# A change to a kernel

A Trainium2 kernel in raw Bass. Each change is traced through the code before it is run; then its result is given, and at the end why.

## The inputs

From the reference program:

~~~python
kernel_name = 'mk_adj_resnorm_d2_adj_r2_43e054'
_drawn_inputs = setup_inputs
def setup_inputs(seed: int=0):
    np.random.seed(seed)
    _w = jnp.asarray
    def _rec_inputs():
        import jax
        import jax.numpy as jnp
        _gk = jax.random.key(seed)
        x = -9.806e-05 + 1 * jax.random.normal(jax.random.fold_in(_gk, 1), (4096, 64), jnp.float32)
        _w = (1.0 + jnp.arange(4096, dtype=jnp.float32)) ** (-0.5)
        _w = _w / _w.mean()
        _pij = jnp.clip(0.00195312 * _w[:, None] * _w[None, :], 0.0, 1.0)
        _a = jax.random.uniform(jax.random.fold_in(_gk, 2), (4096, 4096)) < _pij
        adj = _a.astype(jnp.int32)
        return (x, adj)
    x, adj = _rec_inputs()
    def _L0_gnn_setup():
        import jax, jax.numpy as jnp
        import numpy as np
        ALPHA = 0.2
        NEG_BIG = -9000000000000000.0
        key = jax.random.key(seed)
        k1, k2, k3, k4, k5 = jax.random.split(key, 5)
        N, M, F_in, F_out = (4096, 4096, 64, 64)
        item_embs = jax.random.normal(k1, (N, F_in), dtype=jnp.float32)
        entity_embs = jax.random.normal(k2, (M, F_in), dtype=jnp.float32)
        adj = jax.random.randint(k3, (N, M), 0, 2, dtype=jnp.int32)
        W = jax.random.normal(k4, (F_in, F_out), dtype=jnp.float32)
        a = jax.random.normal(k5, (2 * F_out, 1), dtype=jnp.float32)
        return {'item_embs': item_embs, 'entity_embs': entity_embs, 'adj': adj, 'W': W, 'a': a}
    _L0_gnn_all = _L0_gnn_setup()
    _L0_gnn_in = {k: v for k, v in _L0_gnn_all.items() if k in ('entity_embs', 'W', 'a')}
    del _L0_gnn_all
    def _L1_gnn_setup():
        import jax, jax.numpy as jnp
        import numpy as np
        N = 4096
        F_IN = 64
        F_OUT = 64
        ALPHA = 0.2
        NEG_INF = -9000000000000000.0
        key = jax.random.key(seed)
        k1, k2, k3, k4 = jax.random.split(key, 4)
        h = jax.random.normal(k1, (N, F_IN), dtype=jnp.float32)
        adj = jax.random.randint(k2, (N, N), 0, 2, dtype=jnp.int32)
        W = jax.random.normal(k3, (F_OUT, F_IN), dtype=jnp.float32) * (1.0 / np.sqrt(F_IN))
        a = jax.random.normal(k4, (2 * F_OUT,), dtype=jnp.float32) * (1.0 / np.sqrt(2 * F_OUT))
        return {'h': h, 'adj': adj, 'W': W, 'a': a}
    _L1_gnn_all = _L1_gnn_setup()
    _L1_gnn_in = {k: v for k, v in _L1_gnn_all.items() if k in ('W', 'a')}
    del _L1_gnn_all
    return {'x': x, 'adj': adj, 'L0_gnn_entity_embs': _L0_gnn_in['entity_embs'], 'L0_gnn_W': _L0_gnn_in['W'], 'L0_gnn_a': _L0_gnn_in['a'], 'L1_gnn_W': _L1_gnn_in['W'], 'L1_gnn_a': _L1_gnn_in['a']}
def setup_inputs(seed=0):
    import zlib
    import numpy as np
    out = dict(_drawn_inputs(seed))
    spreads = {}
    factors = {}
    for name, (base, spread) in spreads.items():
        noise = np.random.default_rng([zlib.crc32(name.encode()), seed]).standard_normal(out[name].shape)
        drawn = base * np.exp(spread * noise) if base else spread * noise
        out[name] = jnp.asarray(drawn.astype(out[name].dtype))
    for name, factor in factors.items():
        out[name] = (out[name] * factor).astype(out[name].dtype)
    return out
~~~

## The kernel

This version passes the check below. Parts that the changes do not touch are left out, as marked.

~~~python
from contextlib import ExitStack
import concourse.bass as bass
from concourse import mybir
ALU = mybir.AluOpType
ACT = mybir.ActivationFunctionType
AX = mybir.AxisListType
F32 = mybir.dt.float32
BF16 = mybir.dt.bfloat16
I32 = mybir.dt.int32
U8 = mybir.dt.uint8
P = 128
SLOPE = 0.2
EPS = 1e-5
SHRINK = 2.0 ** -40
BIG = 2.0 ** 60
def two_attention_layers(nc, adj, eT, xT, w0T, a0, w1, w1T, a1, out):
    F, N = xT.shape
    T = N // P
    GT = 8
    G = T // GT
    GW = GT * P
    C = -(-N // 3)
    CHUNKS = [(c, min(c + C, N)) for c in range(0, N, C)]
    BANK = 512
# ... lines 25 to 30 stand in the diff
            return ctx.enter_context(nc.sbuf_tensor(name, shape, dt))
        def sem(name):
            return ctx.enter_context(nc.semaphore(name))
        absent = sb("absent", [P, 2 * GT, N], BF16)
        edges = sb("edges", [P, 3, C], I32)
        d_row = sb("d_row", [P, N], F32)
        s_row = sb("s_row", [P, 2, GW], F32)
        probs = sb("probs", [P, 2, GW], F32)
        nodes = sb("nodes", [P, T, VW], F32)
        entities = sb("entities", [P, T, VW], F32)
# ... lines 41 to 67 stand in the diff
        w0T_sb, w1_sb, w1T_sb = tmp_b[0:F, 0, :], tmp_b[0:F, 1, :], tmp_b[0:F, 3, :]
        a_sb = tmp_b[0:F, 2, 0:4].rearrange("f (l c) -> f l c", l=2)
        a_rep = tmp_a[0:F, 0:4, :].rearrange("f (l h) c -> f l (h c)", l=2)
        sum_rep = tmp_a[0:VW, 0:2, :].rearrange("f a b -> f (a b)")
# ... lines 72 to 78 stand in the diff
        misc = ctx.enter_context(nc.psum_tensor("misc", [P, 2, BANK], F32))
        eT_sb = absent[0:F, GT:GT + 2, :].rearrange("p a b -> p (a b)").bitcast(F32)
        xT_sb = absent[0:F, GT + 2:GT + 4, :].rearrange("p a b -> p (a b)").bitcast(F32)
        spare = probs[:, 0, :].bitcast(U8).rearrange("p (s c) -> p s c", s=2)
# ... lines 83 to 86 left out
        chunk_masked = sem("chunk_masked")
        consts_made = sem("consts_made")
        ones_made = sem("ones_made")
# ... lines 90 to 96 left out
        node_kept = sem("node_kept")
        sum_col_done = sem("sum_col_done")
        sum_rep_made = sem("sum_rep_made")
        sum_done = sem("sum_done")
        sum_kept = sem("sum_kept")
        cols_made = sem("cols_made")
# ... lines 103 to 114 stand in the diff
        used = sem("used")
        acc_kept = sem("acc_kept")
        acc_turned = sem("acc_turned")
        attended_made = sem("attended_made")
# ... lines 119 to 123 left out
        tiles_kept = sem("tiles_kept")
# ... lines 125 to 132 left out
        normed = sem("normed")
        stored = sem("stored")
        block = ctx.enter_context(nc.Block())
        def tiles_place(i):
            return (acc, misc)[i // 2 % 2][:, i % 2, 0:4 * VW].rearrange("p (t f) -> p t f", t=4)
        def turned_place(c):
            return misc[0:F, 0 if c < 6 else c - 6, :]
        def turned_sb(c):
            if c < 6:
                return d_row[0:F, c * BANK:(c + 1) * BANK]
            return s_row[0:F, 1, (c - 6) * BANK:(c - 5) * BANK]
        def node1_places(c):
            if c < 6:
                return misc[:, 1, :], misc[:, 0, 0:8]
            return work[0][:, (c - 6) * BANK:(c - 5) * BANK], acc[:, c - 6, 0:8]
# ... lines 148 to 150 left out
        def _(sp):
            for to, frm in ((w0T_sb, w0T), (a_sb[:, 0, :], a0), (w1_sb, w1), (a_sb[:, 1, :], a1),
                            (w1T_sb, w1T)):
                sp.dma_start(to, frm).then_inc(weights_in, 16)
            sp.dma_start(eT_sb, eT).then_inc(eT_in, 16)
            def load_tile(layer, t, first):
                for c, (a, b) in enumerate(CHUNKS):
                    if not first:
                        sp.wait_ge(chunk_masked, 3 * T * layer + 3 * t + c - 2)
                    sp.dma_start(edges[:, c, 0:b - a], adj[bass.ds(t * P, P), a:b]
# ... lines 161 to 163 left out
            with sp.Fori(1, T) as t:
                load_tile(0, t, False)
            with sp.Fori(0, T) as t:
                load_tile(1, t, False)
            for g in range(G):
                sp.wait_ge(normed, G + g + 1)
# ... lines 170 to 173 left out
        def _(pool):
            steps = [0]
            def mine(ins):
                steps[0] += 1
                ins.then_inc(pool_step, 1)
                pool.wait_ge(pool_step, steps[0])
# ... lines 180 to 186 stand in the diff
                if layer == 0:
# ... lines 188 to 194 stand in the diff
            def diagonal(layer, g):
                n = layer * G + g
                if n >= 2:
                    pool.wait_ge(scored, T * (n - 1))
# ... lines 199 to 206 stand in the diff
                width = F // 2
                while width > 1:
                    mine(pool.tensor_tensor(tmp_a[:, :, 0:width], rows[:, :, 0:width],
                                            rows[:, :, width:2 * width], ALU.add))
                    rows, width = tmp_a, width // 2
                mine(pool.tensor_tensor(stats[:, stat, :], rows[:, :, 0], rows[:, :, 1], ALU.add))
            def finish(layer, g):
                n = layer * G + g
                here = nodes[:, g * GT:(g + 1) * GT, 0:F]
                to = results[layer][:, g * GT:(g + 1) * GT, 0:F]
                pool.wait_ge(attended_made, n + 1)
                pool.wait_ge(sum_kept, layer + 1)
                mine(pool.tensor_tensor(
                    tmp_a[:, :, :], value_sum[:, 0:F].unsqueeze(1).to_broadcast([P, GT, F]),
                    wide(empty[:, n % 2, :]), ALU.mult))
                mine(pool.tensor_tensor(tmp_b[:, :, :], attended[:, :, 0:F], tmp_a[:, :, :], ALU.add))
                pool.wait_ge(den_made, 2 * (n + 1))
                mine(pool.tensor_tensor(tmp_a[:, :, :], tmp_b[:, :, :], wide(dens[:, 1, :]), ALU.mult))
                h, other = tmp_a, tmp_b
                if layer == 0:
                    mine(pool.tensor_tensor(tmp_b[:, :, :], tmp_a[:, :, :], here, ALU.add))
                    h, other = tmp_b, tmp_a
                pool.tensor_scalar(other[:, :, :], h[:, :, :], 0.0, None, ALU.min).then_inc(neg_made, 1)
                mine(pool.tensor_scalar(h[:, :, :], h[:, :, :], 0.0, -1.0, ALU.max, ALU.add))
                pool.wait_ge(neg_exped, n + 1)
                mine(pool.tensor_tensor(h[:, :, :], h[:, :, :], other[:, :, :], ALU.add))
                mine(pool.tensor_tensor(to, here, h[:, :, :], ALU.add))
                row_sums(to, 0)
                mine(pool.tensor_scalar(stats[:, 1, :], stats[:, 0, :], 1.0 / F, None, ALU.mult))
                mine(pool.tensor_tensor(to, to, wide(stats[:, 1, :]), ALU.subtract))
                mine(pool.tensor_tensor(tmp_b[:, :, :], to, to, ALU.mult))
                row_sums(tmp_b, 2)
# ... lines 239 to 252 stand in the diff
        @block.scalar
        def _(act):
            def mask_chunk(layer, t, k, c):
                a, b = CHUNKS[c]
                act.wait_ge(chunk_in[c], 16 * T * layer + 16 * (t + 1))
                nc.scalar.activation(absent[:, k, a:b], edges[:, c, 0:b - a],
# ... lines 259 to 265 stand in the diff
                               .rearrange("p a f -> p (a f)"))
                nc.scalar.activation(probs[:, slot, :], work[slot][:, :], ACT.Exp,
                                     bias=d_col[:, layer, bass.ds(jt, 1)]).then_inc(exped, 1)
            def keep_node1(c):
                tiles = slice(4 * c, 4 * c + 4)
                act.wait_ge(node_done, 8 + c + 1)
                d_all, got = node1_places(c)
                got = got.rearrange("p (t c) -> p t c", t=4)
                ins = nc.scalar.mul(d_row[:, c * BANK:(c + 1) * BANK], d_all, -SHRINK)
                if c >= 6:
# ... lines 276 to 299 stand in the diff
            def keep_acc(n):
                act.wait_ge(used, T * (n + 1))
                if n > 0:
                    act.wait_ge(normed, n)
                for b in range(2):
                    nc.scalar.copy(acc_sb[:, b * BANK:(b + 1) * BANK],
                                   acc[0:VW, b, :]).then_inc(acc_kept, 1)
            def keep_attended(n):
                act.wait_ge(acc_turned, n + 1)
                nc.scalar.copy(attended[:, :, :].rearrange("p (a k) f -> p a (k f)", a=2),
                               misc[:, :, 0:4 * VW]).then_inc(attended_made, 1)
# ... lines 311 to 315 left out
            def group(layer, g):
# ... lines 317 to 320 left out
                if incoming and nxt >= 2:
                    act.wait_ge(filled, T * (nxt - 1))
                def six(q, after):
                    for i in range(SIX):
                        exp_step(layer, g, q * SIX + i, i % 2, n > 0 or "start" not in after or i > 1)
# ... lines 326 to 335 left out
                if n == G - 1:
                    after = {at + 2: c for c, at in enumerate(TURN_AT)}
                    for q in range(1, LEAD // SIX):
# ... lines 339 to 341 left out
                    for jt in range(LEAD, T):
                        exp_step(layer, g, jt, jt % 2, True)
                        if jt in after:
                            keep_node1(after[jt])
                    return
                later = {}
                if g > 0:
                    later[3] = (lambda: exp_neg(layer, g - 1),)
                if g + 1 < G:
                    later[5] = (lambda: keep_spread(n + 1),)
# ... lines 352 to 370 stand in the diff
            mask_tile(0)
            with act.Fori(1, 3) as k:
                mask_tile(k)
            for k in range(3, 7):
                mask_tile(k)
                for i in range(4 * k - 12, 4 * k - 8):
                    keep_tiles(i)
            mask_tile(7)
            act.wait_ge(ones_made, 7)
# ... lines 380 to 386 stand in the diff
                keep_attended(layer * G + G - 1)
                exp_neg(layer, G - 1)
                if layer == 0:
                    keep_node1(6)
                    keep_node1(7)
                    keep_last_cols()
# ... lines 393 to 403 stand in the diff
                                  ALU.mult).then_inc(reps_made, 1)
            dve.wait_ge(consts_made, 1)
            for i in range(2):
                dve.tensor_copy(w_wide[:, i, 0:F], ident[0:F, 0:F])
            dve.wait_ge(weights_done, 1)
            for layer in range(2):
                dve.tensor_copy(w_rep[layer], misc[0:F, 0, layer * P:(layer + 1) * P])
            dve.tensor_copy(w_cols[:, 0:1], misc[0:F, 0, P:P + 1])
            dve.tensor_copy(w_cols[:, 1:2], misc[0:F, 0, 2 * P + 1:2 * P + 2])
            dve.tensor_copy(w_wide[:, 0, F:VW], misc[0:F, 0, 0:1])
            dve.tensor_copy(w_wide[:, 1, F:VW],
                            misc[0:F, 0, 2 * P:2 * P + 1]).then_inc(weights_kept, 1)
            dve.tensor_copy(turner[0:F, 0:F], w1T_sb).then_inc(row_turner_made, 1)
            dve.memset(turner[0:F, F:VW], 0.0).then_inc(row_turner_made, 1)
            dve.memset(turner[F:VW, 0:F], 0.0).then_inc(row_turner_made, 1)
# ... lines 419 to 476 stand in the diff
                dve.wait_ge(attended_made, n + 1)
                dve.scalar_tensor_tensor(out=dens[:, 0, :], in0=empty[:, n % 2, :], scalar=float(N),
                                         in1=attended[:, :, F], op0=ALU.mult,
                                         op1=ALU.add).then_inc(den_made, 1)
                dve.wait_ge(den_made, 2 * n + 1)
                dve.reciprocal(dens[:, 1, :], dens[:, 0, :]).then_inc(den_made, 1)
            def row_sums(layer, g, second):
                n = layer * G + g
                if not second:
                    dve.wait_ge(y_made, layer + 1)
                    dve.tensor_reduce(stats[:, 0, :], results[layer][:, g * GT:(g + 1) * GT, 0:F], AX.X,
                                      ALU.add).then_inc(mean_made, 1)
                else:
                    dve.wait_ge(square_made, layer + 1)
                    dve.tensor_reduce(stats[:, 2, :], tmp_a[:, :, :], AX.X,
# ... lines 492 to 495 left out
            def spread_sum(layer):
                dve.wait_ge(sum_col_done, layer + 1)
                dve.tensor_scalar(sum_rep, ones[0:VW, :], acc[0:VW, 0, 0:1], None,
                                  ALU.mult).then_inc(sum_rep_made, 1)
            finish_steps = [0]
            def mine(ins):
                finish_steps[0] += 1
                ins.then_inc(finish_step, 1)
                dve.wait_ge(finish_step, finish_steps[0])
            def wide(column, width=F):
                return column.unsqueeze(2).to_broadcast([P, GT, width])
            def finish_last(layer):
                n = layer * G + G - 1
                here = nodes[:, (G - 1) * GT:T, 0:F]
                to = results[layer][:, (G - 1) * GT:T, 0:F]
                all_alike = s_row[:, (n + 1) % 2, 0:GT * F].rearrange("p (k f) -> p k f", k=GT)
                mine(dve.tensor_tensor(
                    all_alike, value_sum[:, 0:F].unsqueeze(1).to_broadcast([P, GT, F]),
                    wide(empty[:, n % 2, :]), ALU.mult))
                denominator(layer, G - 1)
                mine(dve.tensor_tensor(tmp_b[:, :, :], attended[:, :, 0:F], all_alike, ALU.add))
                dve.wait_ge(den_made, 2 * (n + 1))
                mine(dve.tensor_tensor(tmp_a[:, :, :], tmp_b[:, :, :], wide(dens[:, 1, :]), ALU.mult))
                h, other = tmp_a, tmp_b
                if layer == 0:
                    mine(dve.tensor_tensor(tmp_b[:, :, :], tmp_a[:, :, :], here, ALU.add))
                    h, other = tmp_b, tmp_a
                dve.tensor_scalar(other[:, :, :], h[:, :, :], 0.0, None, ALU.min).then_inc(neg_made, 1)
                mine(dve.scalar_tensor_tensor(out=h[:, :, :], in0=h[:, :, :], scalar=0.0, in1=here,
                                              op0=ALU.max, op1=ALU.add))
                dve.wait_ge(neg_exped, n + 1)
                dve.scalar_tensor_tensor(out=to, in0=other[:, :, :], scalar=-1.0, in1=h[:, :, :],
# ... lines 528 to 530 left out
                mine(dve.tensor_scalar(stats[:, 1, :], stats[:, 0, :], 1.0 / F, None, ALU.mult))
                mine(dve.tensor_tensor(to, to, wide(stats[:, 1, :]), ALU.subtract))
                dve.tensor_tensor(tmp_a[:, :, :], to, to, ALU.mult).then_inc(square_made, 1)
                row_sums(layer, G - 1, True)
                dve.wait_ge(var_made, layer + 1)
                dve.tensor_scalar(stats[:, 3, :], stats[:, 2, :], 1.0 / F, EPS, ALU.mult,
                                  ALU.add).then_inc(spread_var_made, 1)
                dve.wait_ge(last_scale_made, layer + 1)
                dve.tensor_tensor(to, to, wide(stats[:, 1, :]), ALU.mult).then_inc(normed, 1)
            CUTS = [0, C, 5 * BANK, 6 * BANK, N]
            for layer in range(2):
                if layer == 0:
                    for c in range(N // BANK):
                        dve.wait_ge(node_done, c + 1)
                        dve.tensor_scalar(d_row[:, c * BANK:(c + 1) * BANK],
                                          work[c // 2 % 2][:, c % 2 * BANK:(c % 2 + 1) * BANK],
                                          -SHRINK, None, ALU.mult).then_inc(node_kept, 1)
                    dve.wait_ge(node_kept, 8)
                    for k in range(GT):
                        for c, (a, b) in enumerate(CHUNKS):
# ... lines 551 to 557 stand in the diff
                for g in range(G):
                    n = layer * G + g
                    dve.wait_ge(spread_kept, n + 1)
                    for jt in range(T):
# ... lines 562 to 573 stand in the diff
                                keep_turned(TURN_AT.index(jt))
                            if jt == T - 13:
                                dve.wait_ge(node_kept, 8 + 3)
                            if jt == T - 5:
                                dve.wait_ge(node_kept, 8 + 5)
                            if T - 13 <= jt:
                                piece, k = divmod(jt - (T - 13), GT)
                                lowest_of_piece(G, k, piece, CUTS[piece], CUTS[piece + 1])
                if layer == 0:
                    dve.wait_ge(node_kept, 8 + 6)
                    for k in range(5, GT):
                        lowest_of_piece(G, k, 1, CUTS[1], CUTS[2])
                finish_last(layer)
                if layer == 0:
                    keep_turned(6)
                    keep_turned(7)
                    for k in range(GT):
                        lowest_of_piece(G, k, 2, CUTS[2], CUTS[3], True)
                    dve.wait_ge(node_kept, 8 + 8)
                    for k in range(GT):
# ... lines 594 to 600 stand in the diff
            pe.wait_ge(ones_made, 5)
            pe.wait_ge(weights_in, 16 * 5)
            pe.wait_ge(reps_made, 2)
            for layer, w in ((0, w0T_sb), (1, w1_sb)):
                pe.matmul(misc[0:F, 0, layer * P:(layer + 1) * P], w, a_rep[:, layer, :],
                          start=True, stop=True)
            for layer, w in ((0, w0T_sb), (1, w1_sb)):
                last = pe.matmul(misc[0:F, 0, 2 * P + layer:2 * P + layer + 1], w,
                                 a_sb[:, layer, 0:1], start=True, stop=True)
            last.then_inc(weights_done, 1)
            pe.wait_ge(weights_kept, 1)
            pe.wait_ge(eT_in, 16)
            def entity_rows():
                for c in range(N // BANK):
                    if c >= 4:
                        pe.wait_ge(node_kept, c - 3)
                    pe.matmul(work[c // 2 % 2][:, c % 2 * BANK:(c % 2 + 1) * BANK], w_rep[0],
                              eT_sb[:, c * BANK:(c + 1) * BANK],
                              start=True, stop=True).then_inc(node_done, 1)
            def tiles():
                for i in range(16):
                    if i == 8:
                        pe.wait_ge(xT_in, 16)
                    if i >= 4:
                        pe.wait_ge(tiles_kept, i - 3)
                    for t in range(4):
                        at = (i % 8 * 4 + t) * P
                        last = pe.matmul(tiles_place(i)[:, t, :],
                                         (eT_sb, xT_sb)[i // 8][:, at:at + P],
                                         w_wide[:, i // 8, :], start=True, stop=True)
                    last.then_inc(tiles_done, 1)
            def turn_nodes(c):
                pe.wait_ge(normed, c // 2 + 1)
                if c == 0:
                    pe.wait_ge(consts_made, 1)
                if 0 < c < 7:
                    pe.wait_ge(node_kept, 8 + c)
                pe.wait_ge(attended_made, G - 1 if c < 6 else G)
                pe.wait_ge(lowest_made, G)
                for i in range(4):
                    last = pe.transpose(turned_place(c)[:, i * P:(i + 1) * P],
                                        nodes[:, 4 * c + i, 0:F], ident[:, :])
                last.then_inc(turned_done, 1)
            def node1(c):
                pe.wait_ge(turned_kept, c + 1)
                d_all, got = node1_places(c)
                last = pe.matmul(d_all, w_rep[1], turned_sb(c),
                                 start=True, stop=True)
                if c < 6:
                    last = node1_cols(c)
                last.then_inc(node_done, 1)
            def node1_cols(c):
                got = node1_places(c)[1]
                for i in range(4):
                    last = pe.matmul(got[:, 2 * i:2 * i + 2], turned_sb(c)[:, i * P:(i + 1) * P],
                                     w_cols[:, :], start=True, stop=True)
                return last
            def sum_values(layer):
                if layer == 0:
                    pe.wait_ge(tiles_kept, 16)
                else:
                    pe.wait_ge(node_kept, 8 + 9)
                pe.wait_ge(ones_made, 7)
                for t in range(T):
                    last = pe.matmul(acc[0:VW, 0, 0:1], values[layer][:, t, :], ones[:, 0:1],
                                     start=(t == 0), stop=(t == T - 1))
                last.then_inc(sum_col_done, 1)
            def spread_values(layer):
                pe.wait_ge(sum_rep_made, layer + 1)
                pe.wait_ge(row_turner_made, 4)
                pe.matmul(acc[:, 1, 0:VW], sum_rep,
                          ident[0:VW, 0:VW] if layer == 0 else turner[:, :],
                          start=True, stop=True).then_inc(sum_done, 1)
            def spread(n):
# ... lines 675 to 677 left out
                if n == G:
                    pe.wait_ge(node_kept, 8 + 9)
                for b in range(2):
                    last = pe.matmul(misc[:, b, :], ones[:, :],
# ... lines 682 to 719 stand in the diff
                for b in range(2):
                    if first and n > 0:
                        pe.wait_ge(acc_kept, 2 * n - 1 + b)
                    last = pe.matmul(acc[0:VW, b, :], values_now[:, slot, :],
                                     probs[:, slot, b * BANK:(b + 1) * BANK],
                                     start=first, stop=False, skip_group_check=True)
# ... lines 726 to 731 stand in the diff
                    if n < G:
                        last = pe.transpose(to, mine, ident[0:VW, 0:VW])
                    else:
                        last = pe.matmul(to, mine, turner[:, :], start=True, stop=True)
                last.then_inc(acc_turned, 1)
            def steps(n, a, b):
# ... lines 738 to 744 stand in the diff
                if layer == 0:
                    sum_values(layer)
                    spread_values(layer)
                    spread(0)
                else:
# ... lines 750 to 780 stand in the diff
                        if at in tasks:
# ... lines 782 to 789 stand in the diff
                        turn_nodes(c)
                    for c in (6, 7):
                        node1(c)
                    node1_cols(6)
                    node1_cols(7).then_inc(node_done, 1)
def kernel(x, adj, L0_gnn_entity_embs, L0_gnn_W, L0_gnn_a, L1_gnn_W, L1_gnn_a):
# ... lines 796 to 802 left out
    given = {
        "adj": _np.asarray(adj),
        "eT": e.T, "xT": x.T,
        "w0T": w0.T, "a0": _np.asarray(L0_gnn_a).reshape(2, -1).T,
        "w1": w1, "w1T": w1.T, "a1": _np.asarray(L1_gnn_a).reshape(2, -1).T,
# ... lines 808 to 817 left out
~~~

## The check

Each version is built for the chip and then run in the instruction-level simulator with its race detector on. The run must end, and the outputs must be finite and agree with the reference within bounds. A version can fail by a data race, a semaphore race, a deadlock, NaN or inf, wrong values, a read of memory that it has not written, or a refusal by the build. The simulator fills memory that was never written with NaN and refuses most reads of bytes that still belong to an earlier tile. The race detector takes semaphore waits and drains, with what follows from them, as order. Queue order serves between TensorE's matmuls and transposes, except in the row-tile case below; on another engine it does not order a compute instruction's write after an earlier compute instruction's read, whatever the distance. It also counts as data races, when nothing orders them, two engines on one PSUM bank and 32-partition quadrant, reads included; two matmuls from different row tiles of one tiling mode into one bank and quadrant; and two Pool instructions in which different Q7 cores both read or both write the same 16 partitions, the cores being counted from each operand's start partition. A wait on an engine's compute instruction covers its earlier compute instructions. Most reads of SBUF or PSUM bytes last written under another tensor's name are refused, padding included.

## Change 1, to the kernel above

~~~diff
--- before.py
+++ after.py
@@ -25,6 +25,8 @@
     VW = F + 1
     SIX = 6
     LEAD = 3 * GT
+    SEARCH = 27
+    PIECE = -(-N * GT // SEARCH)
     TURN_AT = (6, 10, 14, 18, 22, 26)
     with ExitStack() as ctx:
         def sb(name, shape, dt):
@@ -41,27 +43,25 @@
         values = [entities, nodes]
         results = [nodes, entities]
         values_now = sb("values_now", [P, 2, VW], F32)
-        unused = sb("unused", [P, C + C // 8], U8)
-        u_rows = sb("u_rows", [P, GW], BF16)
+        unused = sb("unused", [P, C], U8)
+        u_row = sb("u_row", [P, GW], F32)
         attended = sb("attended", [P, GT, VW], F32)
         tmp = sb("tmp", [P, 2, GT, F], F32)
         tmp_a, tmp_b = tmp[:, 0, :, :], tmp[:, 1, :, :]
-        acc_sb = tmp[0:VW, :, :, :].rearrange("p a k f -> p (a k f)")
+        tmp_flat = tmp[:, :, :, :].rearrange("p a k f -> p (a k f)")
+        acc_sb = tmp_flat[0:VW, :]
         ident = sb("ident", [P, P], F32)
-        ident_b = sb("ident_b", [P, P], BF16)
         minus_big = sb("minus_big", [P, P], BF16)
         ones = sb("ones", [P, P], F32)
-        pick = sb("pick", [P, P], BF16)
         value_sum = sb("value_sum", [P, VW], F32)
         d_col = sb("d_col", [P, 2, T], F32)
         nd8_col = sb("nd8_col", [P, 2, T], F32)
-        s_col = sb("s_col", [P, 2, T], F32)
-        s8_col = sb("s8_col", [P, 2, T], F32)
-        low = sb("low", [P, 4, GT], F32)
+        s_col = sb("s_col", [P, T], F32)
+        s8_col = sb("s8_col", [P, T], F32)
+        low = sb("low", [P, GT, 5], F32)
         lowest = sb("lowest", [P, GT], F32)
         empty = sb("empty", [P, 2, GT], F32)
-        guards = sb("guards", [P, 4, GT], F32)
-        u_parts = sb("u_parts", [P, GT, 3], BF16)
+        guards = sb("guards", [P, 3, GT], F32)
         dens = sb("dens", [P, 2, GT], F32)
         stats = sb("stats", [P, 4, GT], F32)
         half_neg = sb("half_neg", [P, GT], F32)
@@ -72,7 +72,7 @@
         w_rep = [tmp_b[0:F, 4:6, :].rearrange("f a b -> f (a b)"),
                  sb("w_rep", [F, P], F32)[:, :]]
         w_cols = sb("w_cols", [F, 2], F32)
-        w_wide = sb("w_wide", [F, 2, VW], F32)
+        w_wide = attended[0:F, 0:2, :]
         turner = sb("turner", [VW, VW], F32)
         work = [ctx.enter_context(nc.psum_tensor(f"work{i}", [P, GW], F32)) for i in range(2)]
         acc = ctx.enter_context(nc.psum_tensor("acc", [P, 2, BANK], F32))
@@ -103,12 +103,13 @@
         row_low = sem("row_low")
         lowest_made = sem("lowest_made")
         pool_step = sem("pool_step")
-        parts_made = sem("parts_made")
+        u_made = sem("u_made")
+        u_diag_made = sem("u_diag_made")
+        u_done = sem("u_done")
+        u_kept = sem("u_kept")
         diag_made = sem("diag_made")
         spread_done = sem("spread_done")
         spread_kept = sem("spread_kept")
-        rows_done = sem("rows_done")
-        rows_kept = sem("rows_kept")
         filled = sem("filled")
         scored = sem("scored")
         exped = sem("exped")
@@ -180,7 +181,6 @@
             mine(pool.memset(ident[:, :], 0.0))
             mine(pool.affine_select(out=ident[:, :], in_=ident[:, :], compare_op=ALU.not_equal,
                                     fill=1.0, base=0, pattern=[[-1, P]], channel_multiplier=1))
-            mine(pool.tensor_copy(ident_b[:, :], ident[:, :]))
             mine(pool.tensor_scalar(minus_big[:, :], ident[:, :], -BIG, None, ALU.mult))
             pool.memset(half_neg[:, :], -0.5).then_inc(consts_made, 1)
             def columns(layer):
@@ -188,7 +188,7 @@
                     pool.wait_ge(tiles_kept, 16)
                 else:
                     pool.wait_ge(node_kept, 8 + 9)
-                mine(pool.tensor_scalar(s8_col[:, layer, :], s_col[:, layer, :], 1 - SLOPE, None,
+                mine(pool.tensor_scalar(s8_col[:, :], s_col[:, :], 1 - SLOPE, None,
                                         ALU.mult))
                 pool.tensor_scalar(nd8_col[:, layer, :], d_col[:, layer, :], -(1 - SLOPE), None,
                                    ALU.mult).then_inc(cols_made, 1)
@@ -199,8 +199,16 @@
                 pool.tensor_tensor(
                     s_row[:, n % 2, :].rearrange("p (k q) -> p k q", k=GT),
                     ident[:, :].unsqueeze(1).to_broadcast([P, GT, P]),
-                    s8_col[:, layer, g * GT:(g + 1) * GT].unsqueeze(2).to_broadcast([P, GT, P]),
+                    s8_col[:, g * GT:(g + 1) * GT].unsqueeze(2).to_broadcast([P, GT, P]),
                     ALU.mult).then_inc(diag_made, 1)
+            def u_diagonal(n):
+                pool.wait_ge(u_made, n + 1)
+                pool.wait_ge(sum_done, n // G + 1)
+                pool.tensor_tensor(
+                    tmp_flat.rearrange("p (k q) -> p k q", k=GT),
+                    ident[:, :].unsqueeze(1).to_broadcast([P, GT, P]),
+                    guards[:, 2, :].unsqueeze(2).to_broadcast([P, GT, P]),
+                    ALU.mult).then_inc(u_diag_made, 1)
             def wide(column):
                 return column.unsqueeze(2).to_broadcast([P, GT, F])
             def row_sums(rows, stat):
@@ -239,14 +247,18 @@
                 mine(pool.tensor_scalar(stats[:, 3, :], stats[:, 2, :], 1.0 / F, EPS, ALU.mult, ALU.add))
                 mine(pool.tensor_tensor(stats[:, 1, :], stats[:, 3, :], half_neg[:, :], ALU.pow))
                 pool.tensor_tensor(to, to, wide(stats[:, 1, :]), ALU.mult).then_inc(normed, 1)
+                pool.wait_ge(normed, n + 1)
             for layer in range(2):
                 columns(layer)
                 diagonal(layer, 0)
+                u_diagonal(layer * G)
                 for g in range(G):
                     if g + 1 < G:
                         diagonal(layer, g + 1)
                     if g > 0:
                         finish(layer, g - 1)
+                    if g + 1 < G:
+                        u_diagonal(layer * G + g + 1)
                 pool.wait_ge(spread_var_made, layer + 1)
                 pool.tensor_tensor(stats[:, 1, :], stats[:, 3, :], half_neg[:, :],
                                    ALU.pow).then_inc(last_scale_made, 1)
@@ -259,7 +271,7 @@
                                      ACT.Relu, bias=1.0, scale=-1.0).then_inc(chunk_masked, 1)
             def exp_step(layer, g, jt, slot, wait_used):
                 n = layer * G + g
-                act.wait_ge(scored, n * T + jt + 1)
+                act.wait_ge(filled, n * T + jt + 1)
                 if wait_used:
                     act.wait_ge(used, n * T + jt - 1)
                 nc.scalar.copy(values_now[:, slot, :], values[layer][:, bass.ds(jt, 1), :]
@@ -276,24 +288,25 @@
                     ins.then_inc(node_kept, 1)
                     return
                 nc.scalar.copy(d_col[:, 1, tiles], got[:, :, 0])
-                nc.scalar.copy(s_col[:, 1, tiles], got[:, :, 1]).then_inc(node_kept, 1)
+                nc.scalar.copy(s_col[:, tiles], got[:, :, 1]).then_inc(node_kept, 1)
             def keep_last_cols():
                 act.wait_ge(node_done, 8 + 9)
                 for c in (6, 7):
                     tiles = slice(4 * c, 4 * c + 4)
                     got = node1_places(c)[1].rearrange("p (t c) -> p t c", t=4)
                     nc.scalar.copy(d_col[:, 1, tiles], got[:, :, 0])
-                    last = nc.scalar.copy(s_col[:, 1, tiles], got[:, :, 1])
+                    last = nc.scalar.copy(s_col[:, tiles], got[:, :, 1])
                 last.then_inc(node_kept, 1)
             def keep_spread(n):
                 act.wait_ge(spread_done, n + 1)
                 nc.scalar.copy(s_row[:, n % 2, :], misc[:, :, :].rearrange("p a b -> p (a b)")
                                ).then_inc(spread_kept, 1)
-            def keep_rows(n):
-                act.wait_ge(rows_done, n + 1)
-                at = 64 * (n % 2)
-                nc.scalar.copy(u_rows[at:at + 3, :], misc[0:3, :, :].rearrange("p a b -> p (a b)")
-                               ).then_inc(rows_kept, 1)
+            def keep_u(n):
+                act.wait_ge(u_done, n + 1)
+                if n > 0:
+                    act.wait_ge(scored, T * n)
+                nc.scalar.copy(u_row[:, :], misc[:, :, :].rearrange("p a b -> p (a b)")
+                               ).then_inc(u_kept, 1)
             def keep_sum(layer):
                 act.wait_ge(sum_done, layer + 1)
                 nc.scalar.copy(value_sum[:, :], acc[:, 1, 0:VW]).then_inc(sum_kept, 1)
@@ -352,19 +365,17 @@
                 six(1, later)
                 with act.Fori(2, GT // 2) as q:
                     six(q, {})
-                with act.Fori(LEAD // 2, T // 2 - 1) as q:
+                with act.Fori(LEAD // 2, T // 2) as q:
                     for i in range(2):
                         exp_step(layer, g, q * 2 + i, i, True)
-                exp_step(layer, g, T - 2, 0, True)
                 if g + 1 < G:
-                    keep_rows(n + 1)
-                exp_step(layer, g, T - 1, 1, True)
+                    keep_u(n + 1)
             def keep_tiles(i):
                 tiles = slice(i % 8 * 4, i % 8 * 4 + 4)
-                to, col = ((entities, d_col), (nodes, s_col))[i // 8]
+                to, col = ((entities, d_col[:, 0, :]), (nodes, s_col))[i // 8]
                 act.wait_ge(tiles_done, i + 1)
                 nc.scalar.copy(to[:, tiles, 0:F], tiles_place(i)[:, :, 0:F])
-                nc.scalar.copy(col[:, 0, tiles], tiles_place(i)[:, :, F]).then_inc(tiles_kept, 1)
+                nc.scalar.copy(col[:, tiles], tiles_place(i)[:, :, F]).then_inc(tiles_kept, 1)
             def mask_tile(k):
                 for c in range(3):
                     mask_chunk(0, k, k, c)
@@ -380,7 +391,7 @@
             for layer in range(2):
                 keep_spread(layer * G)
                 keep_sum(layer)
-                keep_rows(layer * G)
+                keep_u(layer * G)
                 for g in range(G):
                     group(layer, g)
                 keep_acc(layer * G + G - 1)
@@ -393,11 +404,8 @@
         @block.vector
         def _(dve):
             dve.memset(ones[:, :], 1.0).then_inc(ones_made, 1)
-            dve.memset(pick[:, :], 0.0).then_inc(ones_made, 1)
-            dve.memset(u_rows[:, :], 0.0).then_inc(ones_made, 1)
-            dve.wait_ge(ones_made, 3)
-            dve.memset(pick[0:3, :], 1.0).then_inc(ones_made, 1)
-            dve.memset(pick[64:67, :], 1.0).then_inc(ones_made, 1)
+            dve.memset(low[:, :, :], BIG).then_inc(row_low, 1)
+            dve.wait_ge(ones_made, 1)
             dve.wait_ge(weights_in, 16 * 5)
             for layer in range(2):
                 dve.tensor_scalar(a_rep[:, layer, :], ones[0:F, :], a_sb[:, layer, 1:2], None,
@@ -419,58 +427,62 @@
             dve.memset(turner[F:VW, F:VW], 1.0).then_inc(row_turner_made, 1)
             dve.memset(entities[:, :, F:VW], 1.0).then_inc(ones_made, 1)
             dve.memset(nodes[:, :, F:VW], 1.0).then_inc(ones_made, 1)
-            pieces = [0]
+            pieces = [1]
             def lowest_of_piece(n, k, piece, start, end, probs_free=False):
                 dve.wait_ge(chunk_masked, 3 * (n * GT + k) + -(-end // C))
-                if pieces[0] > probs_free:
-                    dve.wait_ge(row_low, pieces[0] - probs_free)
+                dve.wait_ge(row_low, max(1, pieces[0] - probs_free))
                 out = spare[:, pieces[0] % 2, :] if probs_free else unused
                 dve.tensor_tensor_reduce(
                     out=out[:, 0:end - start], in0=absent[:, (n % 2) * GT + k, start:end],
                     in1=d_row[:, start:end], scale=1.0, scalar=BIG, op0=ALU.add, op1=ALU.min,
-                    accum_out=low[:, piece, k:k + 1]).then_inc(row_low, 1)
+                    accum_out=low[:, k, piece:piece + 1]).then_inc(row_low, 1)
                 pieces[0] += 1
-            def lowest_of_group(count):
-                for piece in range(1, count):
-                    dve.wait_ge(row_low, pieces[0])
-                    before = low[:, 0, :] if piece == 1 else lowest[:, :]
-                    ins = dve.tensor_tensor(lowest[:, :], before, low[:, piece, :], ALU.min)
-                    if piece < count - 1:
-                        ins.then_inc(row_low, 1)
-                        pieces[0] += 1
-                ins.then_inc(lowest_made, 1)
+            def search(n, jt):
+                step = jt - 2
+                at, end = step * PIECE, min((step + 1) * PIECE, GT * N)
+                while at < end:
+                    k, start = divmod(at, N)
+                    stop = min(N, start + end - at)
+                    lowest_of_piece(n, k, step - k * N // PIECE, start, stop)
+                    at += stop - start
+            def lowest_of_group(n):
+                dve.wait_ge(row_low, pieces[0])
+                dve.tensor_reduce(lowest[:, :], low[:, :, :], AX.X, ALU.min).then_inc(lowest_made, 1)
+                dve.wait_ge(lowest_made, n + 1)
+                dve.memset(low[:, :, :], BIG).then_inc(row_low, 1)
+                pieces[0] += 1
             guard_steps = [0]
             def guard(layer, g):
                 n = layer * G + g
-                s = s_col[:, layer, g * GT:(g + 1) * GT]
-                highest, m, u, rest = (guards[:, i, :] for i in range(4))
+                s = s_col[:, g * GT:(g + 1) * GT]
+                highest, m, u = (guards[:, i, :] for i in range(3))
                 def mine(ins):
                     guard_steps[0] += 1
                     ins.then_inc(guard_step, 1)
                     dve.wait_ge(guard_step, guard_steps[0])
                 dve.wait_ge(lowest_made, n + 1)
                 if n >= 1:
-                    dve.wait_ge(rows_done, n)
+                    dve.wait_ge(u_diag_made, n)
                 dve.tensor_scalar(empty[:, n % 2, :], lowest[:, :], 0.5, None,
                                   ALU.is_gt).then_inc(empty_made, 1)
                 mine(dve.scalar_tensor_tensor(out=highest, in0=lowest[:, :], scalar=-1.0 / SHRINK,
                                               in1=s, op0=ALU.mult, op1=ALU.add))
                 mine(dve.scalar_tensor_tensor(out=m, in0=highest, scalar=SLOPE, in1=highest,
                                               op0=ALU.mult, op1=ALU.max))
-                dve.scalar_tensor_tensor(out=u_parts[:, :, 0], in0=s, scalar=SLOPE, in1=m,
-                                         op0=ALU.mult, op1=ALU.subtract)
-                mine(dve.scalar_tensor_tensor(out=u, in0=s, scalar=SLOPE, in1=m,
-                                              op0=ALU.mult, op1=ALU.subtract))
-                dve.tensor_tensor(u_parts[:, :, 1], u, u_parts[:, :, 0], ALU.subtract)
-                mine(dve.tensor_tensor(rest, u, u_parts[:, :, 0], ALU.subtract))
-                dve.tensor_tensor(u_parts[:, :, 2], rest, u_parts[:, :, 1],
-                                  ALU.subtract).then_inc(parts_made, 1)
+                dve.scalar_tensor_tensor(out=u, in0=s, scalar=SLOPE, in1=m,
+                                         op0=ALU.mult, op1=ALU.subtract).then_inc(u_made, 1)
             def score_step(layer, g, jt):
                 n = layer * G + g
                 step = n * T + jt
-                dve.wait_ge(filled, step + 1)
+                if step >= 2:
+                    dve.wait_ge(exped, step - 1)
+                if jt == 0:
+                    dve.wait_ge(u_done, n + 1)
+                if jt == 2:
+                    dve.wait_ge(u_kept, n + 1)
+                u = u_row[:, :] if jt >= 2 else misc[:, :, :].rearrange("p a b -> p (a b)")
                 dve.scalar_tensor_tensor(out=work[jt % 2][:, :], in0=s_row[:, n % 2, :],
-                                         scalar=nd8_col[:, layer, jt:jt + 1], in1=work[jt % 2][:, :],
+                                         scalar=nd8_col[:, layer, jt:jt + 1], in1=u,
                                          op0=ALU.max, op1=ALU.add).then_inc(scored, 1)
             def denominator(layer, g):
                 n = layer * G + g
@@ -551,7 +563,7 @@
                             lowest_of_piece(0, k, c, a, b, True)
                         if k == 6:
                             spread_sum(0)
-                    lowest_of_group(3)
+                    lowest_of_group(0)
                     dve.wait_ge(tiles_kept, 16)
                     guard(0, 0)
                 dve.wait_ge(cols_made, layer + 1)
@@ -562,12 +574,10 @@
                         score_step(layer, g, jt)
                         if g > 0 and jt == 6:
                             denominator(layer, g - 1)
-                        if g + 1 < G and 2 <= jt < 2 + LEAD:
-                            k, c = divmod(jt - 2, 3)
-                            lowest_of_piece(n + 1, k, c, *CHUNKS[c])
-                        if g + 1 < G and jt == 2 + LEAD:
-                            lowest_of_group(3)
-                        if g + 1 < G and jt == 3 + LEAD:
+                        if g + 1 < G and 2 <= jt < 2 + SEARCH:
+                            search(n + 1, jt)
+                        if g + 1 < G and jt == 1 + SEARCH:
+                            lowest_of_group(n + 1)
                             guard(layer, g + 1)
                         if n == G - 1:
                             if jt in TURN_AT:
@@ -594,7 +604,7 @@
                         lowest_of_piece(G, k, 3, CUTS[3], CUTS[4], True)
                         if k == 4:
                             spread_sum(1)
-                    lowest_of_group(4)
+                    lowest_of_group(G)
                     guard(1, 0)
         @block.tensor
         def _(pe):
@@ -682,38 +692,20 @@
                                      s_row[:, n % 2, b * BANK:(b + 1) * BANK],
                                      start=True, stop=True)
                 last.then_inc(spread_done, 1)
-            def rows(n):
-                pe.wait_ge(parts_made, n + 1)
+            def spread_u(n):
+                pe.wait_ge(u_diag_made, n + 1)
                 pe.wait_ge(spread_kept, n + 1)
+                for b in range(2):
+                    last = pe.matmul(misc[:, b, :], ones[:, :],
+                                     tmp_flat[:, b * BANK:(b + 1) * BANK], start=True, stop=True)
+                last.then_inc(u_done, 1)
+            def fill(n, jt, slot):
+                pe.wait_ge(scored, n * T + jt + 1)
                 for k in range(GT):
-                    last = pe.matmul(misc[0:3, k // 4, (k % 4) * P:(k % 4 + 1) * P],
-                                     u_parts[:, k, :], ident_b[:, :], start=True, stop=True)
-                last.then_inc(rows_done, 1)
-            def fill_masks_first(n, slot):
-                for k in range(GT):
-                    pe.wait_ge(chunk_masked, 3 * (n * GT + k) + 1)
-                    pe.matmul(work[slot][:, k * P:(k + 1) * P],
-                              absent[:, (n % 2) * GT + k, slot * P:(slot + 1) * P],
-                              minus_big[:, :], start=(k % 4 == 0), stop=False,
-                              skip_group_check=True)
-            def fill_rows_last(n, slot):
-                mine = slice(64 * (n % 2), 64 * (n % 2) + 64)
-                for b in range(2):
-                    cols = slice(b * BANK, (b + 1) * BANK)
-                    last = pe.matmul(work[slot][:, cols], pick[mine, :], u_rows[mine, cols],
-                                     start=False, stop=True, skip_group_check=True)
-                last.then_inc(filled, 1)
-            def fill(n, jt, slot):
-                pe.wait_ge(exped, n * T + jt - 1)
-                mine = slice(64 * (n % 2), 64 * (n % 2) + 64)
-                for b in range(2):
-                    cols = slice(b * BANK, (b + 1) * BANK)
-                    pe.matmul(work[slot][:, cols], pick[mine, :], u_rows[mine, cols],
-                              start=True, stop=False)
-                    for k in range(4 * b, 4 * b + 4):
-                        last = pe.matmul(work[slot][:, k * P:(k + 1) * P],
-                                         absent[:, (n % 2) * GT + k, bass.ds(jt * P, P)],
-                                         minus_big[:, :], start=False, stop=(k % 4 == 3))
+                    last = pe.matmul(work[slot][:, k * P:(k + 1) * P],
+                                     absent[:, (n % 2) * GT + k, bass.ds(jt * P, P)],
+                                     minus_big[:, :], start=False, stop=True,
+                                     skip_group_check=True)
                 last.then_inc(filled, 1)
             def use(n, jt, slot, first):
                 pe.wait_ge(exped, n * T + jt + 1)
@@ -726,6 +718,9 @@
                 last.then_inc(used, 1)
             def turn_acc(n):
                 pe.wait_ge(acc_kept, 2 * (n + 1))
+                if n % G < G - 1:
+                    pe.wait_ge(u_kept, n + 2)
+                    pe.wait_ge(scored, T * (n + 1) + 2)
                 for k in range(GT):
                     to = misc[:, k // 4, (k % 4) * VW:(k % 4 + 1) * VW]
                     mine = acc_sb[:, k * P:(k + 1) * P]
@@ -738,7 +733,7 @@
                 with pe.Fori(a // 2, b // 2) as q:
                     for i in range(2):
                         fill(n, q * 2 + i, i)
-                        use(n, q * 2 + i - 2, i, False)
+                        use(n, q * 2 + i - 1, 1 - i, False)
             entity_rows()
             tiles()
             for layer in range(2):
@@ -750,31 +745,22 @@
                     sum_values(layer)
                     spread(G)
                     spread_values(layer)
+                spread_u(layer * G)
+                pe.wait_ge(sum_kept, layer + 1)
                 for g in range(G):
                     n = layer * G + g
-                    if g == 0:
-                        fill_masks_first(n, 0)
-                        fill_masks_first(n, 1)
-                        rows(n)
-                        pe.wait_ge(rows_kept, n + 1)
-                        fill_rows_last(n, 0)
-                        fill_rows_last(n, 1)
-                        pe.wait_ge(sum_kept, layer + 1)
-                    else:
-                        pe.wait_ge(rows_kept, n + 1)
-                        for jt in range(2):
-                            fill(n, jt, jt)
-                            use(n - 1, T - 2 + jt, jt, False)
-                    for jt in range(2, 4):
-                        fill(n, jt, jt % 2)
-                        use(n, jt - 2, jt % 2, jt == 2)
+                    fill(n, 0, 0)
+                    if g > 0:
+                        use(n - 1, T - 1, 1, False)
+                    fill(n, 1, 1)
+                    use(n, 0, 0, True)
                     tasks = {4: (turn_acc, n - 1)} if g > 0 else {}
                     if g + 1 < G:
-                        tasks[12], tasks[T - 2] = (spread, n + 1), (rows, n + 1)
+                        tasks[12], tasks[T - 2] = (spread, n + 1), (spread_u, n + 1)
                     if n == G - 1:
                         for c, at in enumerate(TURN_AT):
                             tasks[at], tasks[at + 2] = (turn_nodes, c), (node1, c)
-                    done = 4
+                    done = 2
                     for at in sorted({*tasks, T}):
                         if at > done:
                             steps(n, done, at)
@@ -782,8 +768,7 @@
                             task, what = tasks[at]
                             task(what)
                         done = at
-                for jt in range(T - 2, T):
-                    use(layer * G + G - 1, jt, jt % 2, False)
+                use(layer * G + G - 1, T - 1, 1, False)
                 turn_acc(layer * G + G - 1)
                 if layer == 0:
                     for c in (6, 7):
~~~

### Trace

1. The hunks, in diff order.
 - Constants: adds `SEARCH = 27` and `PIECE`.
 - SBUF: `unused` shrinks and `u_rows` becomes fp32 `u_row`. `ident_b`, `pick` and `u_parts` go. `s_col`/`s8_col` lose the layer axis. `low` becomes [P, GT, 5] and `guards` loses a row. `w_wide` becomes a view of `attended`.
 - Semaphores: `parts_made`, `rows_done` and `rows_kept` go; `u_made`, `u_diag_made`, `u_done` and `u_kept` come.
 - Pool: `u_diagonal` writes `tmp_flat`; `finish` ends with a wait on `normed`.
 - Scalar: `exp_step` waits on `filled`; `keep_u` copies `misc` to `u_row`.
 - Vector prologue: four `ones_made` memsets go and a `low` memset on `row_low` comes.
 - Vector body: `search`, a one-reduce `lowest_of_group`, a shorter `guard`, and a `score_step` that writes `work` from SBUF and `misc`.
 - Tensor: `spread_u`; `fill` adds masks onto the scores; `use` is one step behind; `turn_acc` has new waits.

2. Space, since the total is near the limit.
 - Large tensors: absent 131072, edges 16392, d_row 16384, s_row 8192, probs 8192, nodes and entities 16640, values_now 520, unused 1366, u_row 4096, attended 2080, tmp 4096. These sum to 209030.
 - Then ident 512, minus_big 256, ones 512, value_sum 260, the small columns 1344, w_rep 512, w_cols 8, turner 260. The total is 212694.
 - The limit is about 208 KiB, so it fits narrowly. Rounding each tensor up to 32 bytes adds about 138 and still fits.

3. Search arithmetic. `PIECE` = ceil(32768/27) = 1214.
 - Step 0 covers 0..1214 of k=0.
 - Step 3 covers 3642..4856: 454 columns of k=0 in piece 3, then k=1 columns 0..760 in piece 3 - 4096//1214 = 0.
 - Step 26 starts at 31564 and ends at 32768 with k=7, piece 26 - 23 = 3.
 - A row meets at most five pieces, so index 4 is the maximum and `low` has five. A piece of 1214 fits `unused` at 1366. The `CUTS` widths 1366, 1194, 512 and 1024 fit too.
 - Untouched entries hold BIG from the memset, which a minimum ignores.

4. `row_low` counts. The opening memset gives 1 and `pieces = [1]` agrees. Each piece adds one to both. The memset in `lowest_of_group` adds one to both, and the reduce increments only `lowest_made`. `dve.wait_ge(lowest_made, n + 1)` puts the memset after the reduce. The first piece of group G has `probs_free` False and waits for the full count. The counts agree.

5. Does a mask matmul with `start=False` add to the Vector engine's score? The Trainium skill's PSUM page says Vector writes leave the written bits alone and a later matmul adds where the bit is set. `entity_rows` writes all 512 columns of each `work` bank on 128 partitions, and `node1(6)` and `node1(7)` do the same in `work[0]`. No narrower start touches `work`, so the bits stay set and the masks add.

6. `tmp_flat` owners. `u_diagonal(0)` waits for `sum_done` 1, after the `sum_rep` read; the weight views were read earlier on the Tensor queue. `u_diagonal(1)` waits for `u_made` 2, which follows the Vector wait on `u_done` 1. `keep_acc(0)` waits for `used` 32, whose last matmul is issued after `spread_u(1)`. `u_diagonal(2)` follows `finish(0)` and its `normed` wait. Ordered.

7. `misc` after `spread_u(n)`. `turn_acc(n-1)` waits for `u_kept` n+1 and `scored` T*n+2, so it cannot overwrite u early. The readers themselves are another matter. `score_step` at jt=0 waits only `dve.wait_ge(u_done, n + 1)` and reads both banks of `misc`. `keep_u` on Scalar waits for the same `u_done`, plus the previous group's scores, and reads both banks. `u_kept` is awaited only at jt=2. Nothing separates the two reads, and two engines reading one bank and quadrant count as a conflict. This is a fault if execution gets there.

8. The removed prologue memsets and the waits that counted them. Before, the Vector engine incremented `ones_made` for `ones`, `pick`, `u_rows`, `pick[0:3]` and `pick[64:67]`, making 5. `entities[:, :, F:VW]` and `nodes[:, :, F:VW]` then made 7. Those totals match the waits for 5 and 7.
 After the change the increments are:
 - `dve.memset(ones[:, :], 1.0).then_inc(ones_made, 1)`: 1;
 - the `entities` column: 2;
 - the `nodes` column: 3.
 The `low` memset increments `row_low` instead. The Vector wait became `dve.wait_ge(ones_made, 1)` and is met.

9. Were the other waits lowered? The Tensor program still opens with `pe.wait_ge(ones_made, 5)`; that line lies just below the last line of the hunk at old line 594, outside every hunk. `act.wait_ge(ones_made, 7)` after `mask_tile(7)` and `pe.wait_ge(ones_made, 7)` in `sum_values` are also outside every hunk. No other printed line increments `ones_made`. The left-out Vector lines sit in `row_sums`, `keep_turned` and `finish_last`, past the point of interest. The old exact totals of 5 and 7 leave no room for another producer.

10. Can the Vector engine even reach 3 before Tensor moves? It writes `a_rep`, waits for `consts_made`, fills part of `w_wide`, then stops at `dve.wait_ge(weights_done, 1)`. `weights_done` comes from the Tensor matmuls behind the wait for 5. So `ones_made` stands at 1, Tensor waits for 5, and Vector waits for Tensor. Even a free run would end at 3. Before the change all five increments preceded `weights_done`, so this cycle is new.

11. What else stops: `node_done` and `tiles_done` never rise, so Scalar halts in `keep_tiles(0)`, and Pool halts in `columns` at `tiles_kept` 16. No schedule releases them.

12. Ranking. The starved `ones_made` wait is the Tensor program's first instruction and holds on every schedule. The `misc` read pair of step 7 would be a bank conflict, but it needs `spread_u`, which Tensor never reaches. The forecast is a hang at the start, with four increments removed and the waits for 5 and 7 kept.

Verdict before the run: it deadlocks (chance of passing: 2 in 100).

### Result

The version deadlocked.

~~~text
DeadlockException: Deadlock detected!
simulate(): machine quiescent with 32 timeline(s) still parked — deadlock:
  core 0 I-151: parked on SemWait { wait: SyncWait { sync_type: semaphore, id: 144, ant_name: Some("tiles_kept"), wait_mode: sem_ge_imm, wait_value: Some(16), wait_reg: None }, receive_overhead_ns: 35 }
  core 0 I-3043: parked on SemWait { wait: SyncWait { sync_type: semaphore, id: 110, ant_name: Some("weights_done"), wait_mode: sem_ge_imm, wait_value: Some(1), wait_reg: None }, receive_overhead_ns: 7 }
[cut]
~~~

## Trying a fix

Steps 8 to 10 found it: I-3043, parked on `weights_done` 1, and I-151, on `tiles_kept` 16, fit Tensor's unreachable `ones_made` 5; the list is cut. Counts must become 1 and 3. Step 7's `misc` reads, next in line, need `keep_u` behind the second score.

~~~diff
--- before.py
+++ after.py
@@ -304,6 +304,5 @@
             def keep_u(n):
                 act.wait_ge(u_done, n + 1)
-                if n > 0:
-                    act.wait_ge(scored, T * n)
+                act.wait_ge(scored, T * n + 2)
                 nc.scalar.copy(u_row[:, :], misc[:, :, :].rearrange("p a b -> p (a b)")
                                ).then_inc(u_kept, 1)
@@ -388,5 +387,5 @@
                     keep_tiles(i)
             mask_tile(7)
-            act.wait_ge(ones_made, 7)
+            act.wait_ge(ones_made, 3)
             for layer in range(2):
                 keep_spread(layer * G)
@@ -609,5 +608,5 @@
         @block.tensor
         def _(pe):
-            pe.wait_ge(ones_made, 5)
+            pe.wait_ge(ones_made, 1)
             pe.wait_ge(weights_in, 16 * 5)
             pe.wait_ge(reps_made, 2)
@@ -671,5 +670,5 @@
                 else:
                     pe.wait_ge(node_kept, 8 + 9)
-                pe.wait_ge(ones_made, 7)
+                pe.wait_ge(ones_made, 3)
                 for t in range(T):
                     last = pe.matmul(acc[0:VW, 0, 0:1], values[layer][:, t, :], ones[:, 0:1],
~~~

`ones` alone gives 1, and the two value columns bring 3, so all three waits are met. `keep_u(n)` now follows both Vector reads of `misc`; the score at `jt == 2` waits for `u_kept`, so reads never overlap. The second score needs only `exped` T*n, reached before `keep_u(n)`, so no cycle arises. No space is added. The remaining risk is a fault in the rewritten pipeline or the left-out lines that the early hang hid. Chance of passing: 80 in 100.

The patched version passed the check.

The run confirms that 1, 3 and 3 end the hang; it was a simulator run, and the patched version was not run on a chip. The patch cures the fault. The `keep_u` hunk was not tested alone. It puts that copy after the first two scores; waiting for `u_kept` at `jt == 0` and always reading `u_row` would also separate the reads. "needs only `exped` T*n" is false: `u_done` and `spread_kept` are needed too.

## Why change 1 failed

The rule comes from the code: a wait above the sum of the increments never ends. Before the change all five Vector increments came before the wait on `weights_done`, so the Tensor wait for 5 was met, and the two value columns brought the total to 7. A chip would hang too; the Trainium skill's hang page lists unsatisfiable semaphore waits as a cause.

The trace in hindsight. The forecast was right. Steps 8 to 10 decided it.

Step 6 is false in "the weight views were read earlier on the Tensor queue": `w1T_sb` is read by Vector into `turner`, ordered by `pe.wait_ge(row_turner_made, 4)`.

Step 7 is false in "awaited only at jt=2": `turn_acc` also waits on `u_kept`, as that step itself says. Its "waits only" is false for n > 0, where the score at jt=0 also waits for `exped` T*n - 1; that wait does not order it against `keep_u(n)`. The unordered reads include the one at jt=1. No run showed this conflict, because the hang came first and the patched version orders the reads.

Step 9's "leave no room for another producer" was a guess, since these waits accept a larger count. The deadlock fits it, and the patched version passed with 1 and 3.

To carry over. When a change deletes instructions that increment a counting semaphore, recount the remaining increments and compare them with every wait on that semaphore, including waits on other engines that the diff does not touch.
